# A change to a kernel

A Trainium2 kernel in raw Bass for eight cores. Each change is traced through the code before it is run; then its result is given, and at the end why.

## The inputs

From the reference program:

~~~python
kernel_name = 'mk_seq_postln_d1_jaxref_1024_a9e519'
def setup_inputs(seed: int = 0):
    np.random.seed(seed)
    _w = jnp.asarray
    def _L0_attn_setup():
        import jax, jax.numpy as jnp
        import numpy as np
        key = jax.random.key(seed)
        kx, kf = jax.random.split(key)
        x = jax.random.normal(kx, (4, 8192, 1024), dtype=jnp.float32)
        filt = jax.random.normal(kf, (2048,), dtype=jnp.float32)
        return {'x': x, 'filt': filt}
    _L0_attn_in = _L0_attn_setup()
    def _L0_ffn_setup():
        import jax, jax.numpy as jnp
        import numpy as np
        TOP_K = 2
        NUM_EXPERTS = 8
        B, T, H, F = (4, 2048, 1024, 4096)
        key = jax.random.key(seed)
        ks = jax.random.split(key, 6)
        s_in = 1.0 / np.sqrt(H)
        s_ff = 1.0 / np.sqrt(F)
        return {'x': jax.random.normal(ks[0], (B, T, H), dtype=jnp.float32), 'router_w': jax.random.normal(ks[1], (NUM_EXPERTS, H), dtype=jnp.float32) * s_in, 'router_b': jax.random.normal(ks[2], (NUM_EXPERTS,), dtype=jnp.float32) * 0.01, 'gate_w': jax.random.normal(ks[3], (NUM_EXPERTS, F, H), dtype=jnp.float32) * s_in, 'up_w': jax.random.normal(ks[4], (NUM_EXPERTS, F, H), dtype=jnp.float32) * s_in, 'down_w': jax.random.normal(ks[5], (NUM_EXPERTS, H, F), dtype=jnp.float32) * s_ff}
    _L0_ffn_in = _L0_ffn_setup()
    _d = {
        "L0_attn_x": _L0_attn_in["x"],
        "L0_attn_filt": _L0_attn_in["filt"],
        "L0_ffn_router_w": _L0_ffn_in["router_w"],
        "L0_ffn_router_b": _L0_ffn_in["router_b"],
        "L0_ffn_gate_w": _L0_ffn_in["gate_w"],
        "L0_ffn_up_w": _L0_ffn_in["up_w"],
        "L0_ffn_down_w": _L0_ffn_in["down_w"],
    }
    _x0 = _d["L0_attn_x"]
    _d["L0_attn_x"] = jax.random.normal(jax.random.fold_in(jax.random.key(seed), 1), (16, 2048, 1024), dtype=_x0.dtype)
    del _x0
    return _d
~~~

## The kernel

This version passes the check below. Parts that the changes do not touch are left out, as marked.

~~~python
import numpy as np
import ml_dtypes
import concourse.bass as bass
import concourse.mybir as mybir
from concourse.ap import AP
from concourse.bass_utils import run_bass_kernel_spmd
from contextlib import ExitStack
F32 = mybir.dt.float32
BF16 = mybir.dt.bfloat16
I32 = mybir.dt.int32
AF = mybir.ActivationFunctionType
ALU = mybir.AluOpType
AX = mybir.AxisListType
D = 1024
T = 2048
BPC = 2
TOK = BPC * T
NKT = T // 128
NLT = BPC * NKT
NE = 8
FF = 4096
DC = D // 128
EPS = 1e-5
NT = 71
GT = 12
NG = 6
NTG = [12, 12, 12, 12, 12, 11]
NWL = 4
KS = 4
NFO = 8
NPH = 3 * NFO
RING = 3
SLOTB = 8192
NXS = 6
REG = TOK
NRT = 8
NRB = NLT // NRT
NX32 = 6
NYS = 24
TBW = 2 * NRB + 3 + 36 + 2 * KS + 3
TBE = TBW + 7
CW8, CE4, CKK, CEI, CJ, CGM, CJP, CPH = 0, 8, 16, 48, 56, 128, 200, 272
NCONST = 296
ORDER = [(0, NKT - 1 - i) for i in range(8)] \
    + [(b, (7 if b == 0 else NKT - 1) - i) for i in range(8) for b in range(BPC)] \
    + [(1, 7 - i) for i in range(8)]
def tok_tile(l):
    return ORDER[l][0] * NKT + ORDER[l][1]
def t_use_h(g, fo, j):
    if g == 0 and fo == 0:
        return j + min(2 * j + 5, GT)
    return GT + sum(96 + NTG[i + 1] for i in range(g)) + 12 * fo + j
def t_use_x(g, t):
    return t + max(0, (t - 3) // 2) if g == 0 else t_use_h(g - 1, NFO - 1, 11) + 1 + t
def gu_before(g, fo, v):
    return sum(2 * NFO * NTG[i] for i in range(g)) + 2 * NTG[g] * fo + v
def pair_last(g, j):
    return (j // 6) * NTG[g] + min(2 * (j % 6) + 1, NTG[g] - 1)
def phase_at(pn, k):
    g, ph = divmod(pn, NPH)
    fo, c = divmod(ph, 3)
    if c == 2:
        return True, gu_before(g, fo, 2 * NTG[g] * k // NWL)
    return False, gu_before(g, fo, c * NTG[g] + NTG[g] * k // NWL)
def phase_end(pn):
    g, ph = divmod(pn, NPH)
    fo, c = divmod(ph, 3)
    if c == 2:
        return True, gu_before(g, fo, 2 * NTG[g])
    return False, gu_before(g, fo, (c + 1) * NTG[g])
def build_nc():
    nc = bass.Bass("TRN2", target_bir_lowering=False)
    x_in = nc.dram_tensor("x", [TOK, D], F32, kind="ExternalInput")
    mt_in = nc.dram_tensor("mt", [128, T], F32, kind="ExternalInput")
    idn_in = nc.dram_tensor("idn", [128, 128], BF16, kind="ExternalInput")
    ones_in = nc.dram_tensor("ones", [128, 128], BF16, kind="ExternalInput")
    tri_in = nc.dram_tensor("tri", [128, 128], BF16, kind="ExternalInput")
    cst_in = nc.dram_tensor("cst", [128, NCONST], F32, kind="ExternalInput")
    rwt_in = nc.dram_tensor("rwt", [128, DC * NE], F32, kind="ExternalInput")
    rbb_in = nc.dram_tensor("rbb", [128, NE], F32, kind="ExternalInput")
    wall = nc.dram_tensor("wall", [NE * NPH * 128, 4096], F32, kind="ExternalInput")
    yout = nc.dram_tensor("yout", [TOK, D], F32, kind="ExternalOutput")
    y1d = nc.dram_tensor("y1d", [TOK, D], F32, kind="Internal")
    xs = nc.dram_tensor("xs", [NE * REG, D // 2], I32, kind="Internal")
    ys = nc.dram_tensor("ys", [NT * 128, D], F32, kind="Internal")
    TE, VE, SC, GP, SY = nc.tensor, nc.vector, nc.scalar, nc.gpsimd, nc.sync
    with ExitStack() as st:
        def sem(name):
            return st.enter_context(nc.semaphore(name))
        def sb(stack, name, cols, dt):
            return stack.enter_context(nc.sbuf_tensor(name, [128, cols], dt))
# ... lines 92 to 120 left out
        tb = sem("tb")
        xg_ld = [sem(f"xg_ld{s}") for s in range(NXS)]
        w_ld = [sem(f"w_ld{s}") for s in range(RING)]
        stg_set = sem("stg_set")
# ... lines 125 to 127 left out
        t_mm = sem("t_mm")
        t_ev = sem("t_ev")
        dn_mm = sem("dn_mm")
        acc_done = sem("acc_done")
        ys_st = sem("ys_st")
        ga_ld = [sem(f"ga_ld{s}") for s in range(3)]
        gb_ld = [sem(f"gb_ld{s}") for s in range(3)]
        yr_ld = [sem(f"yr_ld{s}") for s in range(3)]
        f1_done = sem("f1_done")
        f2_done = sem("f2_done")
        st2_done = sem("st2_done")
        mv2_done = sem("mv2_done")
        sd2_done = sem("sd2_done")
        rs2_done = sem("rs2_done")
        o_done = sem("o_done")
        y_out = [sem(f"y_out{s}") for s in range(3)]
        p0 = st.enter_context(nc.psum_tensor("p0", [128, 512], F32))
        p1 = st.enter_context(nc.psum_tensor("p1", [128, 512], F32))
        p2 = st.enter_context(nc.psum_tensor("p2", [128, 512], F32))
        pt = [st.enter_context(nc.psum_tensor(f"pt{i}", [128, 1024], BF16)) for i in range(2)]
        p5 = st.enter_context(nc.psum_tensor("p5", [128, 512], F32))
        p6 = st.enter_context(nc.psum_tensor("p6", [128, 512], F32))
        p7 = st.enter_context(nc.psum_tensor("p7", [128, 512], F32))
        mixb = [p0, p1, p2]
        lgb = [p5, p6]
        gub = [p0, p1, p2]
        dnb = [p5, p6, p7]
        idn = sb(st, "idn_sb", 128, BF16)
        cst = sb(st, "cst_sb", NCONST, F32)
        epsc = sb(st, "epsc", 1, F32)
        g1 = sb(st, "g1", NLT, F32)
        g2 = sb(st, "g2", NLT, F32)
        ps1 = sb(st, "ps1", NLT, I32)
        ps2 = sb(st, "ps2", NLT, I32)
        xidx = sb(st, "xidx", 72, I32)
        sltb = sb(st, "sltb", 72, I32)
        widx = sb(st, "widx", NG * KS * NPH, I32)
        ring = sb(st, "ring", RING * KS * SLOTB // 2, BF16)
        stg = [sb(st, f"stg{s}", D, BF16) for s in range(NXS)]
        xs_rows = GP.alloc_register("xs_rows")
        w_rows = GP.alloc_register("w_rows")
        ys_rows = GP.alloc_register("ys_rows")
        GP.reg_mov(xs_rows, NE * REG - 1)
        GP.reg_mov(w_rows, NE * NPH * 128 - 1)
        GP.reg_mov(ys_rows, NT * 128 - 1)
        def cc(off, n):
            return cst[:, off:off + n]
        with ExitStack() as sm:
            mt = sb(sm, "mt_sb", T, BF16)
            ones = sb(sm, "ones_sb", 128, BF16)
            tri = sb(sm, "tri_sb", 128, BF16)
            rw32 = sb(sm, "rw32", DC * NE, F32)
# ... lines 180 to 200 left out
            oh1 = sb(sm, "oh1", NLT * NE, F32)
            oh2 = sb(sm, "oh2", NLT * NE, F32)
# ... lines 203 to 206 left out
            pos1 = sb(sm, "pos1", NLT, F32)
            pos2 = sb(sm, "pos2", NLT, F32)
# ... lines 209 to 235 left out
            ez = sb(sm, "ez", NG * KS, F32)
            off8 = sb(sm, "off8", NE, F32)
            tk2 = sb(sm, "tk2", NLT * NE, F32)
            add1 = sb(sm, "add1", NLT, F32)
            add2 = sb(sm, "add2", NLT, F32)
            def xbf(b, kb, c0=0, n=D):
                return ring[:, (b * NKT + kb) * D + c0:(b * NKT + kb) * D + c0 + n]
            def yhi(l, c0=0, n=D):
                k = l % NYS
                if k < NKT:
                    return ring[:, (BPC * NKT + k) * D + c0:(BPC * NKT + k) * D + c0 + n]
                return yhx[k - NKT][:, c0:c0 + n]
            def v8(buf, n=NRT):
                return buf.rearrange("p (t e) -> p t e", e=NE)
            def col(ap):
                return ap.rearrange("p (t o) -> p t o", o=1)
            def over_t(ap, n):
                return ap.rearrange("p (o e) -> p o e", o=1).broadcast_to([128, n, NE])
            def over_e(ap, n):
                return col(ap).broadcast_to([128, n, NE])
            def a_sync():
                def x32_load(l):
                    SY.dma_start(
                        out=x32[l % NX32][:, :],
                        in_=AP(x_in, tok_tile(l) * 128 * D, [[D, 128], [1, D]])
                    ).then_inc(x32_in[l % NX32], 16)
                x32_load(0)
                x32_load(1)
                x32_load(2)
                SY.dma_start(out=idn[:, :], in_=idn_in.ap()).then_inc(const_in, 16)
                SY.dma_start(out=ones[:, :], in_=ones_in.ap()).then_inc(const_in, 16)
                SY.dma_start(out=tri[:, :], in_=tri_in.ap()).then_inc(const_in, 16)
                SY.dma_start(out=cst[:, :], in_=cst_in.ap()).then_inc(const_in, 16)
                SY.dma_start(out=rw32[:, :], in_=rwt_in.ap()).then_inc(const_in, 16)
                SY.dma_start(out=rb[:, :], in_=rbb_in.ap()).then_inc(const_in, 16)
                for l in range(3, NX32):
                    x32_load(l)
                for l in range(NLT):
                    if l + NX32 < NLT:
                        SY.wait_ge(r1_add, 2 * l + 2)
                        SY.wait_ge(xbf_done, l + 1)
                        x32_load(l + NX32)
                    SY.wait_ge(y1_done, l + 1)
                    SY.dma_start(
                        out=AP(y1d, tok_tile(l) * 128 * D, [[D, 128], [1, D]]),
                        in_=y1w[l % 4][:, :]).then_inc(y1_st[l % 4], 16)
                for s in range(4):
                    SY.wait_ge(y1_st[s], 16 * NLT // 4)
            def a_gpsimd():
                GP.dma_start(out=mt[:, :], in_=mt_in.ap()).then_inc(mt_ld, 16)
                for s in range(NXS):
                    GP.memset(stg[s][:, :], 0.0).then_inc(stg_set)
                def scatter(q):
                    GP.wait_ge(pos_done, q + 1)
                    GP.wait_ge(yhi_done, NRT * q + NRT)
                    for l in range(NRT * q, NRT * q + NRT):
                        if l + NRT + 6 < NLT:
                            GP.wait_ge(y1_done, l + NRT + 6)
                        GP.indirect_dma_start(
                            out=xs.ap(),
                            out_offset=bass.IndirectOffsetOnAxis(
                                ap=pos1i[:, l:l + 1], axis=0),
                            in_=yhi(l).bitcast(I32), in_offset=None,
                            bounds_check=xs_rows, oob_is_err=False
                        ).then_inc(xs_st[q], 16)
                        GP.indirect_dma_start(
                            out=xs.ap(),
                            out_offset=bass.IndirectOffsetOnAxis(
                                ap=pos2i[:, l:l + 1], axis=0),
                            in_=yhi(l).bitcast(I32), in_offset=None,
                            bounds_check=xs_rows, oob_is_err=False
                        ).then_inc(xs_st[q], 16)
                for q in range(NRB):
                    scatter(q)
# ... lines 310 to 389 left out
                def cast(l):
                    b, k = ORDER[l]
                    SC.wait_ge(x32_in[l % NX32], 16 * (l // NX32 + 1))
                    SC.activation(xbf(b, k), x32[l % NX32][:, :],
                                  AF.Copy).then_inc(xbf_done)
# ... lines 395 to 422 left out
            def a_vector():
                VE.memset(macc[:, 0:NE], 0.0).then_inc(macc_done)
                VE.memset(epsc[:, :], EPS).then_inc(eps_set)
                def split():
                    VE.wait_ge(const_in, 16 * 6)
                    rx = rwx[:, :].rearrange("p (c e) -> p c e", e=2 * NE)
                    VE.tensor_copy(out=rx[:, :, 0:NE], in_=v8(rw32[:, :])).then_inc(rw_split)
                    VE.wait_ge(rw_split, 1)
                    VE.tensor_tensor(out=rx[:, :, NE:2 * NE], in0=v8(rw32[:, :]),
                                     in1=rx[:, :, 0:NE], op=ALU.subtract).then_inc(rw_split)
                def norm_stats(l):
                    S, Y = l % 2, l % 4
# ... lines 435 to 452 left out
                def norm_apply(l):
                    S, Y = l % 2, l % 4
                    VE.wait_ge(sd1_done, l + 1)
                    VE.reciprocal(out=rsd[S][:, :], in_=sdv[S][:, :]).then_inc(rs1_done)
                    VE.wait_ge(rs1_done, l + 1)
                    VE.tensor_scalar(out=y1w[Y][:, :], in0=y1w[Y][:, :],
                                     scalar1=mv[S][:, 0:1], scalar2=rsd[S][:, :],
                                     op0=ALU.subtract, op1=ALU.mult).then_inc(y1_done)
                def low(l):
                    VE.wait_ge(y1_done, l + 1)
                    VE.wait_ge(yhi_done, l + 1)
                    if l >= 2:
                        VE.wait_ge(yt_mm, 2 * (l - 2) + 2)
                    VE.tensor_tensor(out=ylo[l % 2][:, :], in0=y1w[l % 4][:, :], in1=yhi(l),
                                     op=ALU.subtract).then_inc(ylo_done)
                RT = 16
# ... lines 469 to 564 left out
            def tables():
# ... lines 566 to 622 left out
                VE.tensor_tensor(out=ten[:, :], in0=ten[:, :], in1=lst[:, :],
                                 op=ALU.add).then_inc(tb)
                jb = col(cc(CJ, 72)).broadcast_to([128, 72, NE])
                VE.tensor_tensor(out=v8(sa[:, :]), in0=jb, in1=over_t(tbs[:, :], 72),
# ... lines 627 to 639 left out
                VE.wait_ge(tb, b + 23)
                VE.reduce_sum(out=col(exj[:, 1:73]), in_=v8(tm[:, :]), axis=AX.X).then_inc(tb)
                VE.reduce_sum(out=col(kbj[:, :]), in_=v8(sa[:, :]), axis=AX.X).then_inc(tb)
                VE.wait_ge(tb, b + 25)
                VE.tensor_tensor(out=v8(tm[:, :]), in0=v8(sel[:, :]), in1=over_t(cnt[:, :], 72),
# ... lines 645 to 647 left out
                VE.scalar_tensor_tensor(out=rkj[:, :], in0=kbj[:, :], scalar=-128.0,
                                        in1=cc(CJP, 72), op0=ALU.mult,
                                        op1=ALU.add).then_inc(tb)
                VE.wait_ge(tb, b + 28)
                VE.reduce_sum(out=col(cj[:, :]), in_=v8(tm[:, :]), axis=AX.X).then_inc(tb)
                VE.tensor_tensor(out=nq[:, :], in0=nq[:, :], in1=cc(CGM, 72),
                                 op=ALU.mult).then_inc(tb)
                VE.wait_ge(tb, b + 30)
                VE.tensor_tensor_scan(out=sl[:, :], data0=cc(CGM, 72), data1=nq[:, :],
                                      initial=0.0, op0=ALU.mult, op1=ALU.add).then_inc(tb)
                VE.tensor_tensor(out=oob[:, :], in0=rkj[:, :], in1=cj[:, :],
                                 op=ALU.is_ge).then_inc(tb)
                VE.wait_ge(tb, b + 32)
                VE.scalar_tensor_tensor(out=rkj[:, :], in0=exj[:, 1:73], scalar=float(REG),
                                        in1=rkj[:, :], op0=ALU.mult, op1=ALU.add).then_inc(tb)
                VE.tensor_scalar(out=sltb[:, :], in0=sl[:, :], scalar1=float(SLOTB), scalar2=None,
                                 op0=ALU.mult).then_inc(tb)
                VE.tensor_scalar(out=exj[:, 1:73], in0=exj[:, 1:73], scalar1=1.0, scalar2=None,
                                 op0=ALU.add).then_inc(tb)
                VE.wait_ge(tb, b + 35)
                VE.scalar_tensor_tensor(out=xidx[:, :], in0=oob[:, :], scalar=100000.0,
                                        in1=rkj[:, :], op0=ALU.mult, op1=ALU.add).then_inc(tb)
                n = b + 36
                esv = es[:, :].rearrange("p (g k) -> p g k", k=KS)
                for k in range(KS):
# ... lines 673 to 677 left out
                    VE.reduce_max(out=esv[:, :, k:k + 1],
                                  in_=esx[:, :].rearrange("p (g j) -> p g j", j=GT),
                                  axis=AX.X).then_inc(tb)
                    n += 2
                VE.wait_ge(tb, n)
# ... lines 683 to 685 left out
                VE.scalar_tensor_tensor(out=eb[:, :], in0=es[:, :], scalar=float(NPH * 128),
                                        in1=ez[:, :], op0=ALU.mult, op1=ALU.add).then_inc(tb)
                VE.wait_ge(tb, n + 2)
                VE.tensor_tensor(
# ... lines 690 to 692 left out
                    in1=cc(CPH, NPH).rearrange("p (o h) -> p o h", o=1)
                        .broadcast_to([128, NG * KS, NPH]), op=ALU.add).then_inc(tb)
                VE.scalar_tensor_tensor(out=off8[:, :], in0=tbs[:, :], scalar=128.0,
                                        in1=cc(CE4, NE), op0=ALU.mult,
                                        op1=ALU.subtract).then_inc(tb)
                VE.wait_ge(tb, n + 4)
                for oh, ad, pf, pi in ((oh1, add1, pos1, ps1), (oh2, add2, pos2, ps2)):
                    VE.wait_ge(tb, n + 4)
                    VE.tensor_tensor(out=v8(tk2[:, :]), in0=v8(oh[:, :]),
                                     in1=over_t(off8[:, :], NLT), op=ALU.mult).then_inc(tb)
                    VE.wait_ge(tb, n + 5)
                    VE.reduce_sum(out=col(ad[:, :]), in_=v8(tk2[:, :]), axis=AX.X).then_inc(tb)
                    VE.wait_ge(tb, n + 6)
                    VE.tensor_tensor(out=pi[:, :], in0=pf[:, :], in1=ad[:, :],
                                     op=ALU.add).then_inc(tb)
                    n += 3
            a_sync()
            a_gpsimd()
            a_tensor()
            a_scalar()
            a_vector()
        with ExitStack() as sf:
            xT = sb(sf, "xT", DC * GT * 128, BF16)
            hT = sb(sf, "hT", 4 * GT * 128, BF16)
            acc = [sb(sf, f"acc{t}", D, F32) for t in range(GT)]
            sil = [sb(sf, f"sil{s}", 256, F32) for s in range(4)]
            hs = [sb(sf, f"hs{s}", 512, BF16) for s in range(3)]
            ring_at = nc.lookup_mloc(ring).addr
            xTv = xT[:, :].rearrange("p (c k) -> p c k", k=GT * 128)
            hTv = hT[:, :].rearrange("p (c k) -> p c k", k=GT * 128)
            def b_gpsimd():
                def x_gather(g, t):
                    n = g * GT + t
                    if n >= NXS:
                        gp, tp = divmod(n - NXS, GT)
                        GP.wait_ge(t_mm, t_use_x(gp, tp) + 1)
                    GP.indirect_dma_start(
                        out=stg[n % NXS][:, :].bitcast(I32), out_offset=None, in_=xs.ap(),
                        in_offset=bass.IndirectOffsetOnAxis(ap=xidx[:, n:n + 1], axis=0),
                        bounds_check=xs_rows, oob_is_err=False
                    ).then_inc(xg_ld[n % NXS], 16)
                def w_load(pn, k):
                    g, ph = divmod(pn, NPH)
                    if pn >= RING:
                        down, n = phase_end(pn - RING)
                        if k == 0 and down:
                            GP.wait_ge(dn_mm, n)
                        elif k == 0:
                            GP.wait_ge(gu_mm, n)
                        else:
                            down, n = phase_at(pn - RING + 1, k)
                            GP.wait_ge(dn_mm if down else gu_mm, n)
                    i = (g * KS + k) * NPH + ph
                    at = (pn % RING) * KS * 4096 + k * 4096
                    GP.indirect_dma_start(
                        out=ring[:, at:at + 4096],
                        out_offset=None, in_=wall.ap(),
                        in_offset=bass.IndirectOffsetOnAxis(ap=widx[:, i:i + 1], axis=0),
                        bounds_check=w_rows, oob_is_err=False
                    ).then_inc(w_ld[pn % RING], 16)
                GP.wait_ge(tb, TBW)
                GP.wait_ge(mix_mm, 2 * NLT)
                for k in range(NWL):
                    w_load(0, k)
                GP.wait_ge(stg_set, NXS)
                for q in range(NRB):
                    GP.wait_ge(xs_st[q], 2 * NRT * 16)
                for t in range(NXS):
                    x_gather(0, t)
                GP.wait_ge(mix_mm, 2 * NLT)
                for k in range(NWL):
                    w_load(1, k)
                for t in range(NXS, GT):
                    x_gather(0, t)
                for g in range(NG):
                    for ph in range(NPH):
                        pn = g * NPH + ph
                        for k in range(NWL if pn > 1 else 0):
                            w_load(pn, k)
                            if g > 0 and ph == 1:
                                for t in range(NXS, NTG[g]):
                                    if 2 * (t - NXS) * NWL // 24 == k:
                                        x_gather(g, t)
                        if g + 1 < NG and ph == 6:
                            for t in range(NXS):
                                x_gather(g + 1, t)
            def b_sync():
                for g in range(NG):
                    for t in range(NTG[g]):
                        SY.wait_ge(acc_done, gu_before(g, NFO - 1, 2 * t + 2))
                        SY.dma_start(
                            out=AP(ys, (g * GT + t) * 128 * D, [[D, 128], [1, D]]),
                            in_=acc[t][:, :]).then_inc(ys_st, 16)
                SY.wait_ge(ys_st, 16 * NT)
            def b_tensor():
                slot = [[TE.alloc_register(f"slot{p}_{t}") for t in range(GT)] for p in range(2)]
# ... lines 789 to 793 left out
                def w_ap(i):
                    return ring[:, bass.ds((wrow[i] - ring_at) // 2, 512)]
                def x_transposes(g, t):
                    n = g * GT + t
                    k = t_use_x(g, t)
                    TE.wait_ge(xg_ld[n % NXS], 16 * (n // NXS + 1))
                    if k >= 2:
                        TE.wait_ge(t_ev, k - 1)
                    for dc in range(DC):
                        tr = TE.transpose(pt[k % 2][:, dc * 128:(dc + 1) * 128],
                                          stg[n % NXS][:, dc * 128:(dc + 1) * 128], idn[:, :])
                    tr.then_inc(t_mm)
                def h_transposes(g, fo, j):
                    c, i = divmod(j, 6)
                    k = t_use_h(g, fo, j)
                    hp = (g * NFO + fo) * 12 + j
                    n = min(2, NTG[g] - 2 * i)
                    TE.wait_ge(hm_done, gu_before(g, fo, pair_last(g, j) + 1))
                    TE.wait_ge(t_ev, k - 1)
                    for s in range(2):
                        for u in range(n):
                            tr = TE.transpose(
                                pt[k % 2][:, s * 256 + u * 128:s * 256 + (u + 1) * 128],
                                hs[hp % 3][:, u * 256 + s * 128:u * 256 + (s + 1) * 128],
                                idn[:, :])
                    tr.then_inc(t_mm)
                def gate_up(g, fo, v):
                    c, t = divmod(v, NTG[g])
# ... lines 822 to 824 left out
                    if t == 0:
                        TE.wait_ge(w_ld[pn % RING], 64 * (pn // RING + 1))
                    if fo == 0 and c == 0:
                        TE.wait_ge(t_ev, t_use_x(g, t) + 1)
                    if n >= 3:
                        TE.wait_ge(hm_done, n - 2)
# ... lines 831 to 837 left out
                def down(g, fo, w):
# ... lines 839 to 842 left out
                    if w == 0:
                        TE.wait_ge(w_ld[pn % RING], 64 * (pn // RING + 1))
                    TE.wait_ge(t_ev, t_use_h(g, fo, 6 + t // 2) + 1)
                    if m >= 3:
# ... lines 847 to 853 left out
                    mm.then_inc(dn_mm)
                TE.wait_ge(tb, TBW)
                for t in range(GT):
                    TE.reg_load(slot[0][t], sltb[0:1, t:t + 1])
# ... lines 858 to 880 left out
            def b_scalar():
                def x_evict(g, t):
                    k = t_use_x(g, t)
                    SC.wait_ge(t_mm, k + 1)
                    SC.activation(xTv[:, :, t * 128:(t + 1) * 128],
                                  pt[k % 2][:, :].rearrange("p (c k) -> p c k", k=128),
                                  AF.Copy).then_inc(t_ev)
                def h_evict(g, fo, j):
                    c, i = divmod(j, 6)
                    k = t_use_h(g, fo, j)
                    n = min(2, NTG[g] - 2 * i)
                    SC.wait_ge(t_mm, k + 1)
                    SC.activation(
                        hTv[:, 2 * c:2 * c + 2, i * 256:i * 256 + n * 128],
                        pt[k % 2][:, 0:512].rearrange("p (s k) -> p s k", k=256)[:, :, 0:n * 128],
                        AF.Copy).then_inc(t_ev)
                for s in range(4):
                    SC.wait_ge(y1_st[s], 16 * NLT // 4)
                SC.wait_ge(tb, TBE)
                x_evict(0, 0)
                x_evict(0, 1)
# ... lines 902 to 923 left out
                            for t in range(NTG[g + 1]):
                                x_evict(g + 1, t)
            def b_vector():
                for g in range(NG):
                    nt = NTG[g]
                    for fo in range(NFO):
                        for v in range(2 * nt):
                            n = gu_before(g, fo, v)
                            c, t = divmod(v, nt)
                            j = c * 6 + t // 2
                            hp = (g * NFO + fo) * 12 + j
                            VE.wait_ge(sil_done, n + 1)
                            if hp >= 3:
                                gp, rem = divmod(hp - 3, NFO * 12)
                                VE.wait_ge(t_mm, t_use_h(gp, rem // 12, rem % 12) + 1)
                            VE.tensor_tensor(out=hs[hp % 3][:, (t % 2) * 256:(t % 2 + 1) * 256],
                                             in0=sil[n % 4][:, :], in1=gub[n % 3][:, 256:512],
                                             op=ALU.mult).then_inc(hm_done)
                        for w in range(2 * nt):
                            t, dh = divmod(w, 2)
                            m = gu_before(g, fo, w)
                            av = acc[t][:, dh * 512:(dh + 1) * 512]
                            VE.wait_ge(dn_mm, m + 1)
                            if fo == 0:
                                if g > 0:
                                    VE.wait_ge(ys_st, 16 * g * GT)
                                VE.tensor_copy(out=av, in_=dnb[m % 3][:, :]).then_inc(acc_done)
                            else:
                                VE.wait_ge(acc_done, gu_before(g, fo - 1, w) + 1)
                                VE.tensor_tensor(out=av, in0=dnb[m % 3][:, :], in1=av,
                                                 op=ALU.add).then_inc(acc_done)
            b_gpsimd()
            b_sync()
# ... lines 957 to 960 left out
        with ExitStack() as sz:
# ... lines 962 to 966 left out
            mv2 = [sb(sz, f"mv2_{s}", 2, F32) for s in range(2)]
            sd2 = [sb(sz, f"sd2_{s}", 1, F32) for s in range(2)]
            rs2 = [sb(sz, f"rs2_{s}", 1, F32) for s in range(2)]
            def c_gpsimd():
                for l in range(NLT):
                    S = l % 3
                    if l >= 3:
                        GP.wait_ge(f1_done, l - 2)
                    GP.indirect_dma_start(
                        out=ga[S][:, :], out_offset=None, in_=ys.ap(),
                        in_offset=bass.IndirectOffsetOnAxis(ap=ps1[:, l:l + 1], axis=0),
                        bounds_check=ys_rows, oob_is_err=False).then_inc(ga_ld[S], 16)
                    if l >= 3:
                        GP.wait_ge(f2_done, l - 2)
                    GP.indirect_dma_start(
                        out=gb[S][:, :], out_offset=None, in_=ys.ap(),
                        in_offset=bass.IndirectOffsetOnAxis(ap=ps2[:, l:l + 1], axis=0),
                        bounds_check=ys_rows, oob_is_err=False).then_inc(gb_ld[S], 16)
            def c_sync():
                for l in range(NLT + 3):
                    if l < NLT:
                        if l >= 3:
                            SY.wait_ge(o_done, l - 2)
                        SY.dma_start(
                            out=yr[l % 3][:, :],
                            in_=AP(y1d, tok_tile(l) * 128 * D, [[D, 128], [1, D]])
                        ).then_inc(yr_ld[l % 3], 16)
                    if l >= 3:
                        k = l - 3
                        SY.wait_ge(o_done, k + 1)
                        SY.dma_start(
                            out=AP(yout, tok_tile(k) * 128 * D, [[D, 128], [1, D]]),
                            in_=ob[k % 3][:, :]).then_inc(y_out[k % 3], 16)
                for s in range(3):
                    SY.wait_ge(y_out[s], 16 * ((NLT - s + 2) // 3))
            def c_scalar():
                for l in range(NLT):
                    SC.wait_ge(mv2_done, l + 1)
                    if l >= 2:
                        SC.wait_ge(rs2_done, l - 1)
                    SC.activation(sd2[l % 2][:, :], mv2[l % 2][:, 1:2], AF.Sqrt,
                                  bias=epsc[:, :]).then_inc(sd2_done)
            def c_vector():
                def combine(l):
                    S, H = l % 3, l % 2
                    VE.wait_ge(ga_ld[S], 16 * (l // 3 + 1))
                    VE.wait_ge(yr_ld[S], 16 * (l // 3 + 1))
                    VE.scalar_tensor_tensor(out=yr[S][:, :], in0=ga[S][:, :],
                                            scalar=g1[:, l:l + 1], in1=yr[S][:, :],
                                            op0=ALU.mult, op1=ALU.add).then_inc(f1_done)
                    VE.wait_ge(gb_ld[S], 16 * (l // 3 + 1))
                    VE.wait_ge(f1_done, l + 1)
                    VE.scalar_tensor_tensor(out=yr[S][:, :], in0=gb[S][:, :],
                                            scalar=g2[:, l:l + 1], in1=yr[S][:, :],
                                            op0=ALU.mult, op1=ALU.add).then_inc(f2_done)
                    VE.wait_ge(f2_done, l + 1)
                    VE.bn_stats(st2[H][:, 0:6], yr[S][:, 0:512]).then_inc(st2_done)
                    VE.bn_stats(st2[H][:, 6:12], yr[S][:, 512:1024]).then_inc(st2_done)
                    VE.wait_ge(st2_done, 2 * l + 2)
                    VE.bn_aggr(mv2[H][:, :], st2[H][:, :]).then_inc(mv2_done)
                def norm(l):
                    S, H = l % 3, l % 2
                    VE.wait_ge(sd2_done, l + 1)
                    VE.reciprocal(out=rs2[H][:, :], in_=sd2[H][:, :]).then_inc(rs2_done)
                    VE.wait_ge(rs2_done, l + 1)
                    if l >= 3:
                        VE.wait_ge(y_out[S], 16 * (l // 3))
                    VE.tensor_scalar(out=ob[S][:, :], in0=yr[S][:, :],
                                     scalar1=mv2[H][:, 0:1], scalar2=rs2[H][:, :],
                                     op0=ALU.subtract, op1=ALU.mult).then_inc(o_done)
                for l in range(NLT):
                    combine(l)
                    if l >= 1:
                        norm(l - 1)
                norm(NLT - 1)
# ... lines 1042 to 1058 left out
    idn = np.eye(128, dtype=np.float32).astype(ml_dtypes.bfloat16)
# ... lines 1060 to 1063 left out
    cst = np.zeros((128, NCONST), dtype=np.float32)
# ... lines 1065 to 1103 left out
~~~

## The check

Each version is built for the chip and then run in the instruction-level simulator with its race detector on. The run must end, and the outputs must be finite and agree with the reference within bounds. A version can fail by a data race, a semaphore race, a deadlock, NaN or inf, wrong values, a read of memory that it has not written, or a refusal by the build. The simulator fills memory that was never written with NaN and refuses most reads of bytes that still belong to an earlier tile.

## Change 1, to the kernel above

~~~diff
--- before.py
+++ after.py
@@ -35,10 +35,12 @@
 REG = TOK
 NRT = 8
 NRB = NLT // NRT
+LATE = (NG - 1) * GT * 128
+NEB = 5
 NX32 = 6
 NYS = 24
 TBW = 2 * NRB + 3 + 36 + 2 * KS + 3
-TBE = TBW + 7
+TBE = TBW + 17
 CW8, CE4, CKK, CEI, CJ, CGM, CJP, CPH = 0, 8, 16, 48, 56, 128, 200, 272
 NCONST = 296
 ORDER = [(0, NKT - 1 - i) for i in range(8)] \
@@ -68,6 +70,16 @@
     if c == 2:
         return True, gu_before(g, fo, 2 * NTG[g])
     return False, gu_before(g, fo, (c + 1) * NTG[g])
+def early_at(fo, v):
+    for i in range(4):
+        a = (4 + 5 * i, 6 + 5 * i) if fo == 0 else (1 + 6 * i, 3 + 6 * i)
+        if v in a:
+            return 4 * fo + i, a.index(v)
+    return None
+EARLY_LD = {(0, 0, 0): 0, (0, 0, 2): 1, (0, 0, 3): 2, (0, 1, 1): 3}
+EARLY_LD.update({(fo, c, k): 4 * fo + i for fo in range(1, NFO)
+                 for i, (c, k) in ((1, (0, 1)), (2, (0, 3)), (3, (1, 1)))})
+EARLY_LD.update({(fo - 1, 1, 3): 4 * fo for fo in range(1, NFO)})
 def build_nc():
     nc = bass.Bass("TRN2", target_bir_lowering=False)
     x_in = nc.dram_tensor("x", [TOK, D], F32, kind="ExternalInput")
@@ -130,6 +142,13 @@
         dn_mm = sem("dn_mm")
         acc_done = sem("acc_done")
         ys_st = sem("ys_st")
+        ey_ld = [sem(f"ey_ld{s}") for s in range(2)]
+        ea_ld = [sem(f"ea_ld{s}") for s in range(2)]
+        eb_ld = [sem(f"eb_ld{s}") for s in range(2)]
+        e1_done = sem("e1_done")
+        e2_done = sem("e2_done")
+        ez_st = sem("ez_st")
+        gab_set = sem("gab_set")
         ga_ld = [sem(f"ga_ld{s}") for s in range(3)]
         gb_ld = [sem(f"gb_ld{s}") for s in range(3)]
         yr_ld = [sem(f"yr_ld{s}") for s in range(3)]
@@ -139,6 +158,7 @@
         mv2_done = sem("mv2_done")
         sd2_done = sem("sd2_done")
         rs2_done = sem("rs2_done")
+        nm2_done = sem("nm2_done")
         o_done = sem("o_done")
         y_out = [sem(f"y_out{s}") for s in range(3)]
         p0 = st.enter_context(nc.psum_tensor("p0", [128, 512], F32))
@@ -153,26 +173,35 @@
         gub = [p0, p1, p2]
         dnb = [p5, p6, p7]
         idn = sb(st, "idn_sb", 128, BF16)
-        cst = sb(st, "cst_sb", NCONST, F32)
         epsc = sb(st, "epsc", 1, F32)
         g1 = sb(st, "g1", NLT, F32)
         g2 = sb(st, "g2", NLT, F32)
+        g1e = sb(st, "g1e", NLT, F32)
+        g2e = sb(st, "g2e", NLT, F32)
+        g1l = sb(st, "g1l", NLT, F32)
+        g2l = sb(st, "g2l", NLT, F32)
+        ps1l = sb(st, "ps1l", NLT, I32)
+        ps2l = sb(st, "ps2l", NLT, I32)
         ps1 = sb(st, "ps1", NLT, I32)
         ps2 = sb(st, "ps2", NLT, I32)
         xidx = sb(st, "xidx", 72, I32)
         sltb = sb(st, "sltb", 72, I32)
         widx = sb(st, "widx", NG * KS * NPH, I32)
         ring = sb(st, "ring", RING * KS * SLOTB // 2, BF16)
-        stg = [sb(st, f"stg{s}", D, BF16) for s in range(NXS)]
+        stga = sb(st, "stg", NXS * D, BF16)
+        stg = [stga[:, s * D:(s + 1) * D] for s in range(NXS)]
         xs_rows = GP.alloc_register("xs_rows")
         w_rows = GP.alloc_register("w_rows")
         ys_rows = GP.alloc_register("ys_rows")
+        ys_early = GP.alloc_register("ys_early")
         GP.reg_mov(xs_rows, NE * REG - 1)
         GP.reg_mov(w_rows, NE * NPH * 128 - 1)
         GP.reg_mov(ys_rows, NT * 128 - 1)
+        GP.reg_mov(ys_early, LATE - 1)
         def cc(off, n):
             return cst[:, off:off + n]
         with ExitStack() as sm:
+            cst = sb(sm, "cst_sb", NCONST, F32)
             mt = sb(sm, "mt_sb", T, BF16)
             ones = sb(sm, "ones_sb", 128, BF16)
             tri = sb(sm, "tri_sb", 128, BF16)
@@ -236,6 +265,7 @@
             ez = sb(sm, "ez", NG * KS, F32)
             off8 = sb(sm, "off8", NE, F32)
             tk2 = sb(sm, "tk2", NLT * NE, F32)
+            ismain = sb(sm, "ismain", NLT, F32)
             add1 = sb(sm, "add1", NLT, F32)
             add2 = sb(sm, "add2", NLT, F32)
             def xbf(b, kb, c0=0, n=D):
@@ -284,7 +314,7 @@
             def a_gpsimd():
                 GP.dma_start(out=mt[:, :], in_=mt_in.ap()).then_inc(mt_ld, 16)
                 for s in range(NXS):
-                    GP.memset(stg[s][:, :], 0.0).then_inc(stg_set)
+                    GP.memset(stg[s], 0.0).then_inc(stg_set)
                 def scatter(q):
                     GP.wait_ge(pos_done, q + 1)
                     GP.wait_ge(yhi_done, NRT * q + NRT)
@@ -696,16 +726,31 @@
                                         in1=cc(CE4, NE), op0=ALU.mult,
                                         op1=ALU.subtract).then_inc(tb)
                 VE.wait_ge(tb, n + 4)
-                for oh, ad, pf, pi in ((oh1, add1, pos1, ps1), (oh2, add2, pos2, ps2)):
+                for oh, ad, pf, pi, gg, ge, gl, pl in (
+                        (oh1, add1, pos1, ps1, g1, g1e, g1l, ps1l),
+                        (oh2, add2, pos2, ps2, g2, g2e, g2l, ps2l)):
                     VE.wait_ge(tb, n + 4)
                     VE.tensor_tensor(out=v8(tk2[:, :]), in0=v8(oh[:, :]),
                                      in1=over_t(off8[:, :], NLT), op=ALU.mult).then_inc(tb)
                     VE.wait_ge(tb, n + 5)
                     VE.reduce_sum(out=col(ad[:, :]), in_=v8(tk2[:, :]), axis=AX.X).then_inc(tb)
                     VE.wait_ge(tb, n + 6)
-                    VE.tensor_tensor(out=pi[:, :], in0=pf[:, :], in1=ad[:, :],
+                    VE.tensor_tensor(out=ad[:, :], in0=pf[:, :], in1=ad[:, :],
                                      op=ALU.add).then_inc(tb)
-                    n += 3
+                    VE.wait_ge(tb, n + 7)
+                    VE.tensor_copy(out=pi[:, :], in_=ad[:, :]).then_inc(tb)
+                    VE.tensor_scalar(out=ismain[:, :], in0=ad[:, :], scalar1=float(LATE),
+                                     scalar2=None, op0=ALU.is_lt).then_inc(tb)
+                    VE.wait_ge(tb, n + 9)
+                    VE.tensor_tensor(out=ge[:, :], in0=gg[:, :], in1=ismain[:, :],
+                                     op=ALU.mult).then_inc(tb)
+                    VE.scalar_tensor_tensor(out=pl[:, :], in0=ismain[:, :], scalar=1e6,
+                                            in1=ad[:, :], op0=ALU.mult,
+                                            op1=ALU.add).then_inc(tb)
+                    VE.wait_ge(tb, n + 10)
+                    VE.tensor_tensor(out=gl[:, :], in0=gg[:, :], in1=ge[:, :],
+                                     op=ALU.subtract).then_inc(tb)
+                    n += 8
             a_sync()
             a_gpsimd()
             a_tensor()
@@ -717,17 +762,39 @@
             acc = [sb(sf, f"acc{t}", D, F32) for t in range(GT)]
             sil = [sb(sf, f"sil{s}", 256, F32) for s in range(4)]
             hs = [sb(sf, f"hs{s}", 512, BF16) for s in range(3)]
+            eb3 = sb(sf, "eb3", D, F32)
             ring_at = nc.lookup_mloc(ring).addr
             xTv = xT[:, :].rearrange("p (c k) -> p c k", k=GT * 128)
             hTv = hT[:, :].rearrange("p (c k) -> p c k", k=GT * 128)
+            def ebuf(n):
+                k = n % NEB
+                if k < 3:
+                    return stga[:, k * 2 * D:(k + 1) * 2 * D].bitcast(F32)
+                return eb3[:, :] if k == 3 else acc[GT - 1][:, :]
             def b_gpsimd():
+                def early_gathers(l):
+                    if l == 0:
+                        GP.wait_ge(t_mm, t_use_x(NG - 1, NTG[NG - 1] - 1) + 1)
+                        GP.wait_ge(ys_st, 16 * GT * (NG - 1))
+                    if l >= 2:
+                        GP.wait_ge(ez_st, 16 * (l - 1))
+                    GP.indirect_dma_start(
+                        out=ebuf(3 * l + 1), out_offset=None, in_=ys.ap(),
+                        in_offset=bass.IndirectOffsetOnAxis(ap=ps1[:, l:l + 1], axis=0),
+                        bounds_check=ys_early, oob_is_err=False).then_inc(ea_ld[l % 2], 16)
+                    if l >= 1:
+                        GP.wait_ge(e1_done, l)
+                    GP.indirect_dma_start(
+                        out=ebuf(3 * l + 2), out_offset=None, in_=ys.ap(),
+                        in_offset=bass.IndirectOffsetOnAxis(ap=ps2[:, l:l + 1], axis=0),
+                        bounds_check=ys_early, oob_is_err=False).then_inc(eb_ld[l % 2], 16)
                 def x_gather(g, t):
                     n = g * GT + t
                     if n >= NXS:
                         gp, tp = divmod(n - NXS, GT)
                         GP.wait_ge(t_mm, t_use_x(gp, tp) + 1)
                     GP.indirect_dma_start(
-                        out=stg[n % NXS][:, :].bitcast(I32), out_offset=None, in_=xs.ap(),
+                        out=stg[n % NXS].bitcast(I32), out_offset=None, in_=xs.ap(),
                         in_offset=bass.IndirectOffsetOnAxis(ap=xidx[:, n:n + 1], axis=0),
                         bounds_check=xs_rows, oob_is_err=False
                     ).then_inc(xg_ld[n % NXS], 16)
@@ -769,6 +836,11 @@
                         pn = g * NPH + ph
                         for k in range(NWL if pn > 1 else 0):
                             w_load(pn, k)
+                            if pn >= (NG - 1) * NPH + 2:
+                                run = pn - 2 - (NG - 1) * NPH
+                                at = (run // 3, run % 3, k)
+                                if at in EARLY_LD:
+                                    early_gathers(EARLY_LD[at])
                             if g > 0 and ph == 1:
                                 for t in range(NXS, NTG[g]):
                                     if 2 * (t - NXS) * NWL // 24 == k:
@@ -776,8 +848,30 @@
                         if g + 1 < NG and ph == 6:
                             for t in range(NXS):
                                 x_gather(g + 1, t)
+                early_gathers(NLT - 1)
             def b_sync():
+                def early_row(l):
+                    if l == 0:
+                        SY.wait_ge(t_mm, t_use_x(NG - 1, NTG[NG - 1] - 1) + 1)
+                    if l >= 2:
+                        SY.wait_ge(e2_done, l - 1)
+                    SY.dma_start(
+                        out=ebuf(3 * l),
+                        in_=AP(y1d, tok_tile(l) * 128 * D, [[D, 128], [1, D]])
+                    ).then_inc(ey_ld[l % 2], 16)
+                def early_store(l):
+                    SY.wait_ge(e2_done, l + 1)
+                    SY.dma_start(
+                        out=AP(y1d, tok_tile(l) * 128 * D, [[D, 128], [1, D]]),
+                        in_=ebuf(3 * l + 2)).then_inc(ez_st, 16)
                 for g in range(NG):
+                    if g == NG - 1:
+                        early_row(0)
+                        early_row(1)
+                        for l in range(NLT):
+                            early_store(l)
+                            if l + 2 < NLT:
+                                early_row(l + 2)
                     for t in range(NTG[g]):
                         SY.wait_ge(acc_done, gu_before(g, NFO - 1, 2 * t + 2))
                         SY.dma_start(
@@ -801,7 +895,8 @@
                         TE.wait_ge(t_ev, k - 1)
                     for dc in range(DC):
                         tr = TE.transpose(pt[k % 2][:, dc * 128:(dc + 1) * 128],
-                                          stg[n % NXS][:, dc * 128:(dc + 1) * 128], idn[:, :])
+                                          stga[:, n % NXS * D + dc * 128:
+                                               n % NXS * D + (dc + 1) * 128], idn[:, :])
                     tr.then_inc(t_mm)
                 def h_transposes(g, fo, j):
                     c, i = divmod(j, 6)
@@ -924,6 +1019,19 @@
                             for t in range(NTG[g + 1]):
                                 x_evict(g + 1, t)
             def b_vector():
+                def early_sum(l, step):
+                    if step == 0:
+                        VE.wait_ge(ey_ld[l % 2], 16 * (l // 2 + 1))
+                        VE.wait_ge(ea_ld[l % 2], 16 * (l // 2 + 1))
+                        VE.scalar_tensor_tensor(
+                            out=ebuf(3 * l + 1), in0=ebuf(3 * l + 1), scalar=g1e[:, l:l + 1],
+                            in1=ebuf(3 * l), op0=ALU.mult, op1=ALU.add).then_inc(e1_done)
+                    else:
+                        VE.wait_ge(eb_ld[l % 2], 16 * (l // 2 + 1))
+                        VE.wait_ge(e1_done, l + 1)
+                        VE.scalar_tensor_tensor(
+                            out=ebuf(3 * l + 2), in0=ebuf(3 * l + 2), scalar=g2e[:, l:l + 1],
+                            in1=ebuf(3 * l + 1), op0=ALU.mult, op1=ALU.add).then_inc(e2_done)
                 for g in range(NG):
                     nt = NTG[g]
                     for fo in range(NFO):
@@ -939,6 +1047,8 @@
                             VE.tensor_tensor(out=hs[hp % 3][:, (t % 2) * 256:(t % 2 + 1) * 256],
                                              in0=sil[n % 4][:, :], in1=gub[n % 3][:, 256:512],
                                              op=ALU.mult).then_inc(hm_done)
+                            if g == NG - 1 and early_at(fo, v):
+                                early_sum(*early_at(fo, v))
                         for w in range(2 * nt):
                             t, dh = divmod(w, 2)
                             m = gu_before(g, fo, w)
@@ -967,22 +1077,25 @@
             mv2 = [sb(sz, f"mv2_{s}", 2, F32) for s in range(2)]
             sd2 = [sb(sz, f"sd2_{s}", 1, F32) for s in range(2)]
             rs2 = [sb(sz, f"rs2_{s}", 1, F32) for s in range(2)]
+            nm2 = [sb(sz, f"nm2_{s}", 1, F32) for s in range(2)]
             def c_gpsimd():
+                GP.wait_ge(gab_set, 6)
                 for l in range(NLT):
                     S = l % 3
                     if l >= 3:
                         GP.wait_ge(f1_done, l - 2)
                     GP.indirect_dma_start(
                         out=ga[S][:, :], out_offset=None, in_=ys.ap(),
-                        in_offset=bass.IndirectOffsetOnAxis(ap=ps1[:, l:l + 1], axis=0),
+                        in_offset=bass.IndirectOffsetOnAxis(ap=ps1l[:, l:l + 1], axis=0),
                         bounds_check=ys_rows, oob_is_err=False).then_inc(ga_ld[S], 16)
                     if l >= 3:
                         GP.wait_ge(f2_done, l - 2)
                     GP.indirect_dma_start(
                         out=gb[S][:, :], out_offset=None, in_=ys.ap(),
-                        in_offset=bass.IndirectOffsetOnAxis(ap=ps2[:, l:l + 1], axis=0),
+                        in_offset=bass.IndirectOffsetOnAxis(ap=ps2l[:, l:l + 1], axis=0),
                         bounds_check=ys_rows, oob_is_err=False).then_inc(gb_ld[S], 16)
             def c_sync():
+                SY.wait_ge(ez_st, 16 * NLT)
                 for l in range(NLT + 3):
                     if l < NLT:
                         if l >= 3:
@@ -1000,24 +1113,36 @@
                 for s in range(3):
                     SY.wait_ge(y_out[s], 16 * ((NLT - s + 2) // 3))
             def c_scalar():
-                for l in range(NLT):
+                def root(l):
                     SC.wait_ge(mv2_done, l + 1)
                     if l >= 2:
                         SC.wait_ge(rs2_done, l - 1)
                     SC.activation(sd2[l % 2][:, :], mv2[l % 2][:, 1:2], AF.Sqrt,
                                   bias=epsc[:, :]).then_inc(sd2_done)
+                def apply(l):
+                    S, H = l % 3, l % 2
+                    SC.wait_ge(nm2_done, l + 1)
+                    if l >= 3:
+                        SC.wait_ge(y_out[S], 16 * (l // 3))
+                    SC.activation(ob[S][:, :], yr[S][:, :], AF.Identity, bias=nm2[H][:, :],
+                                  scale=rs2[H][:, :]).then_inc(o_done)
+                for l in range(NLT):
+                    root(l)
+                    if l >= 1:
+                        apply(l - 1)
+                apply(NLT - 1)
             def c_vector():
                 def combine(l):
                     S, H = l % 3, l % 2
                     VE.wait_ge(ga_ld[S], 16 * (l // 3 + 1))
                     VE.wait_ge(yr_ld[S], 16 * (l // 3 + 1))
                     VE.scalar_tensor_tensor(out=yr[S][:, :], in0=ga[S][:, :],
-                                            scalar=g1[:, l:l + 1], in1=yr[S][:, :],
+                                            scalar=g1l[:, l:l + 1], in1=yr[S][:, :],
                                             op0=ALU.mult, op1=ALU.add).then_inc(f1_done)
                     VE.wait_ge(gb_ld[S], 16 * (l // 3 + 1))
                     VE.wait_ge(f1_done, l + 1)
                     VE.scalar_tensor_tensor(out=yr[S][:, :], in0=gb[S][:, :],
-                                            scalar=g2[:, l:l + 1], in1=yr[S][:, :],
+                                            scalar=g2l[:, l:l + 1], in1=yr[S][:, :],
                                             op0=ALU.mult, op1=ALU.add).then_inc(f2_done)
                     VE.wait_ge(f2_done, l + 1)
                     VE.bn_stats(st2[H][:, 0:6], yr[S][:, 0:512]).then_inc(st2_done)
@@ -1027,13 +1152,16 @@
                 def norm(l):
                     S, H = l % 3, l % 2
                     VE.wait_ge(sd2_done, l + 1)
+                    if l >= 2:
+                        VE.wait_ge(o_done, l - 1)
                     VE.reciprocal(out=rs2[H][:, :], in_=sd2[H][:, :]).then_inc(rs2_done)
                     VE.wait_ge(rs2_done, l + 1)
-                    if l >= 3:
-                        VE.wait_ge(y_out[S], 16 * (l // 3))
-                    VE.tensor_scalar(out=ob[S][:, :], in0=yr[S][:, :],
-                                     scalar1=mv2[H][:, 0:1], scalar2=rs2[H][:, :],
-                                     op0=ALU.subtract, op1=ALU.mult).then_inc(o_done)
+                    VE.scalar_tensor_tensor(out=nm2[H][:, :], in0=mv2[H][:, 0:1], scalar=-1.0,
+                                            in1=rs2[H][:, :], op0=ALU.mult,
+                                            op1=ALU.mult).then_inc(nm2_done)
+                for s in range(3):
+                    VE.memset(ga[s][:, :], 0.0).then_inc(gab_set)
+                    VE.memset(gb[s][:, :], 0.0).then_inc(gab_set)
                 for l in range(NLT):
                     combine(l)
                     if l >= 1:
~~~

### Trace

1. Hunks in order.
- Constants: `LATE` = 5·12·128 = 7680, `NEB` = 5, `TBE` from `TBW + 7` to `TBW + 17`.
- `early_at`, `EARLY_LD`: the schedule of 32 early tiles inside group 5.
- New semaphores: `ey_ld`, `ea_ld`, `eb_ld` (two each), and single `e1_done`, `e2_done`, `ez_st`, `gab_set`, `nm2_done`.
- SBUF: `cst` moves from `st` to `sm`; six [128,32] tables are added; `stg` becomes slices of `stga`; `ismain` and `eb3` are new; `ys_early` register.
- `tables`: final loop grows from 3 to 8 instructions a pass.
- Phase b: `ebuf`, `early_gathers` (GP), `early_row`/`early_store` (SY), `early_sum` (VE); the transposes read `stga`.
- Phase c: gathers use `ps1l`/`ps2l`, `ga`/`gb` are zeroed, SY waits `ez_st`, the final scaling moves from VE to ScalarE.

2. Counts on `tb`. `off8` brings it to n+4. Pass one: tk2 n+5, reduce n+6, add n+7, copy n+8, ismain n+9, ge n+10, pl n+11, gl n+12; then `n += 8`. Two passes end at n+20. `TBW` is n+3, so `TBW + 17` = n+20, which matches. Waits n+9 and n+10 cover the reads of `ismain` and `ge`. The second pass waits for all of the first at `VE.wait_ge(tb, n + 4)`, so `tk2` and `ismain` may be rewritten.

3. Space in phase b, in bytes. `st`: ring 98304, stga 12288, idn 256, epsc 32 padded, ten [128,32] tables 1280, xidx and sltb 576, widx 2304; sum 115040. `sf`: xT 24576, hT 12288, acc 49152, sil 4096, hs 3072, eb3 4096; sum 97280. Total 212320 against about 208 KiB, the usable size by the Trainium skill's SBUF page. It fits by about 500 bytes, which keeping `cst` (1184) in `st` would have broken. The `sm` total is left out; there `st` and `sm` together grow by 896 bytes.

4. Does anything read `cst` after its bytes are reused? Its printed readers are in `tables`, all before the count n+20. ScalarE waits `TBE` before its first write into `sf`, and the other `sf` writers follow it. No later read is printed.

5. Are `ps1` and `g1e` ready for early use? `early_gathers(0)` waits `t_mm` at `t_use_x(5,10) + 1`; those transposes wait on `t_ev`, which ScalarE raises only after `SC.wait_ge(tb, TBE)`. VE follows through `ea_ld`.

6. Are the early buffers free and finite? `ebuf` k=0,1,2 are stg pairs; the same `t_mm` wait follows the last transpose reading any stg slot. k=3 is `eb3`, first filled whole by `early_row(1)` (n=3). k=4 is `acc[11]`, unused in group 5 because NTG[5]=11, and its group-4 store is covered by `ys_st` ≥ 960. A gather that skips rows keeps old bytes: staged bf16 pairs, group-4 sums or earlier rows, all finite, and `g1e` is zero there. Rows kept are below 7680, all stored by then. No store of group 5 can help fill 960, since SY issues those only after every `early_store`.

7. Buffer reuse. Row l+2 goes into the buffer of `ebuf(3l+1)`, whose last read is the second sum of l; `early_row` waits `e2_done` l+1. The second gather of l goes into the buffer of row l-1, last read by e1(l-1); `GP.wait_ge(e1_done, l)` covers it. The first gather of l goes into the buffer of `ebuf(3(l-2)+2)`, the source of store l-2; only `GP.wait_ge(ez_st, 16 * (l - 1))` protects it.

8. Does 16·(l-1) on `ez_st` prove that stores 0..l-2 landed? Take l=5: the wait is 64, meant for stores 0..3. SY runs `early_store(3)`, `early_row(5)`, then `early_store(4)` once `e2_done` reaches 5. Nothing on SY waits for `ez_st`. Sum e2(4) needs `eb_ld[0]`, `e1_done` and group-5 position fo=1, v=3. Gather 4 waited only for `ez_st` ≥ 48, that is store 2. Its second gather waits `e1_done`, not store 3.

9. Could GP's own step hold store 4 back? `early_gathers(5)` sits at (1,0,1), after `gu_mm` passes two units of fo=1. Weights of that run were loaded before, so TE, ScalarE and VE can reach v=3 without GP passing its wait. Hence store 4 may be issued while store 3 is in flight and GP still waits for 64. Both increment the same `ez_st`.

10. The DMA page of the Trainium skill says two in-flight DMAs sharing a semaphore can fill a count with the later one's early engine completions, and that completion is not FIFO per issuing engine. So 64 can be met with 15 increments of store 3 and one of store 4. Gather 5 then writes `ebuf(16)`, which is `ebuf(11)`, the source of store 3. Store 3 usually has several microseconds before store 4 is issued, so values would likely be right, but no dependency orders the increments. The same holds for middle and late l.

11. The other DMA semaphores, for contrast. `ey_ld`: row l+2 follows e2(l), so VE has passed its wait. `eb_ld`: the second gather of l+2 follows e1(l+1), after the wait of e2(l). `ea_ld`: gather l+2 is held by `ez_st` 16·(l+1); that count cannot be reached without store l having been issued in normal order, after e1(l). `y_out` and `ys_st` have no later store issuable before the wait.

12. Deadlock. `EARLY_LD` reaches l=0..30, as run stops at 21 = (7,0); l=31 is the trailing call. Gather 4 at (0,1,3) needs e1(3) at v=19 of fo=0, whose weights are loaded. Gather 30 at (7,0,3) comes after the last `w_load(143, 3)`. In group 5 v=21 is the last, and `early_at` uses it. No cycle appears.

13. Phase c. `ga`/`gb` zeroes are awaited by `gab_set` 6; stale rows later are finite under zero `g1l`. The end of phase b is partly left out; the gathers of all `ys` rows already depended on an ordering there. Reciprocal l waits `o_done` l-1, so `apply(l-2)` has read `rs2` and `nm2`. `apply` keeps the `y_out` wait taken from `norm`. ScalarE's root(l), apply(l-1) order meets VE's combine(l), norm(l-1) without a cycle. Operands are SBUF fp32 and [P,1] columns.

14. Weighing. Counts, space, finiteness and the phase-c handover close. The one open item is `ez_st`: a running count over DMA stores, several of which may be in flight, where every other ring has a semaphore per slot. A detector working from order rather than timing should report that wait. The forecast is a semaphore race; the matching data race on the store's source is its consequence.

Verdict before the run: it fails with a semaphore race (chance of passing: 27 in 100).

### Result

The version failed with a semaphore race.

~~~text
SemaphoreRace: Pool (I-4695) waits for semaphore $167 ez_st >= 16, which can be met by SP (I-5107) (incremented it to 16) and also by SP (I-5111) (incremented it to 32): on hardware the wait may pass after either.
~~~

## Trying a fix

Steps 8 to 10 found this fault. The message shows it at l=2: Pool's `ez_st >= 16` means store 0 (I-5107), but store 1 (I-5111, to 32) needs nothing behind that wait. Each parity of l needs its own semaphore, since store l follows gather l.

~~~diff
--- before.py
+++ after.py
@@ -148,5 +148,5 @@
         e1_done = sem("e1_done")
         e2_done = sem("e2_done")
-        ez_st = sem("ez_st")
+        ez_st = [sem(f"ez_st{s}") for s in range(2)]
         gab_set = sem("gab_set")
         ga_ld = [sem(f"ga_ld{s}") for s in range(3)]
@@ -778,5 +778,5 @@
                         GP.wait_ge(ys_st, 16 * GT * (NG - 1))
                     if l >= 2:
-                        GP.wait_ge(ez_st, 16 * (l - 1))
+                        GP.wait_ge(ez_st[l % 2], 16 * (l // 2))
                     GP.indirect_dma_start(
                         out=ebuf(3 * l + 1), out_offset=None, in_=ys.ap(),
@@ -864,5 +864,5 @@
                     SY.dma_start(
                         out=AP(y1d, tok_tile(l) * 128 * D, [[D, 128], [1, D]]),
-                        in_=ebuf(3 * l + 2)).then_inc(ez_st, 16)
+                        in_=ebuf(3 * l + 2)).then_inc(ez_st[l % 2], 16)
                 for g in range(NG):
                     if g == NG - 1:
@@ -1096,5 +1096,6 @@
                         bounds_check=ys_rows, oob_is_err=False).then_inc(gb_ld[S], 16)
             def c_sync():
-                SY.wait_ge(ez_st, 16 * NLT)
+                for s in range(2):
+                    SY.wait_ge(ez_st[s], 16 * NLT // 2)
                 for l in range(NLT + 3):
                     if l < NLT:
~~~

Before gather l, the semaphore of its parity must hold 16 * (l // 2), exactly stores up to l-2. Its next increment is store l, which follows `e2_done` of l and so both gathers behind the wait. The final waits are 256 each, for 16 stores a parity. One semaphore is added and SBUF is unchanged. The schedule keeps its order, so no cycle is expected. The remaining risk is a second fault in left-out lines or phase c. Chance of passing: 85 in 100.

The patched version passed the check.

The pass confirms in the simulator that a semaphore per parity of l closes the race, and that no second fault stops the check; the patched version was not run on a chip. It cures the fault: gather l still follows stores 0 to l-2, through its own wait and the previous gather's. No overlap is given up. The printed code shows no other wait to mend.

## Why change 1 failed

The rule that decides the case is on the Trainium skill's DMA page: completion is not FIFO per issuing engine, and of two DMAs in flight on one semaphore the later can fill the count meant for the earlier. An increment outside the count is safe when it is ordered after the wait, or after the increments that the wait counted.

Before the change there were no early stores and no `ez_st`. The phase-a stores to `y1d` counted on `y1_st[l % 4]`, one semaphore per source buffer.

By that page a chip could overwrite a store's source and put wrong rows in `y1d`; not run.

The trace in hindsight. The forecast was right. Steps 7 to 10 decided it. The arithmetic of step 10 holds: 48 + 15 + 1 = 64, and `ebuf(16)` is `ebuf(11)`.

Step 8 is false in "Nothing on SY waits for `ez_st`": `c_sync` waits 16·32 = 512, though only after every store, so the finding stands. Step 14 is too strong in "every other ring has a semaphore per slot": the stores from the `acc` buffers all count on one `ys_st`, which is safe for the reason in step 11, and the five early buffers are loaded under semaphores chosen by l % 2.

Step 3's `sm` total, part of step 4 and step 13's handover from phase b rested on left-out lines. The consequence named in step 14, the store's source overwritten, is removed in the patched version, whose pass also supports the space and count steps in the simulator.

To carry over. When a change adds DMA stores whose completion frees a buffer slot, check whether a later store can be issued on the same semaphore before the wait passes; if it can, and nothing orders it after the increments that the wait counts, the running count does not identify which store landed.
